# A change to a kernel

A Trainium2 kernel in raw Bass. Each change is traced through the code before it is run; then its result is given, and at the end why.

## The kernel

This version passes the check below. Parts that the changes do not touch are left out, as marked.

~~~python
from contextlib import ExitStack
import concourse.bass as bass
from concourse import mybir
F32 = mybir.dt.float32
I32 = mybir.dt.int32
U32 = mybir.dt.uint32
BF16 = mybir.dt.bfloat16
ALU = mybir.AluOpType
ACT = mybir.ActivationFunctionType
AX = mybir.AxisListType
ds = bass.ds
P = 128
# ... lines 13 to 19 left out
SEG = 10
TOPK = 3
# ... lines 22 to 25 left out
def model_kernel(nc, x, W_dt_t, b_dt, W_bc_t, A_log, D_param, gate_t, fc1_t, fc1_b, mult_t, fc2_t,
                 fc2_b, s_fc1_t, s_fc1_b, s_mult, s_fc2_t, s_fc2_b, out):
    NB, T, D = x.shape
    N = A_log.shape[1]
    E, F = mult_t.shape[1], mult_t.shape[0]
    FS = s_mult.shape[0]
    TOK = NB * T
    TILES = TOK // P
    KD = D // P
# ... lines 35 to 39 left out
    NORMS = -(-T // SEG)
    Q = 32
    GT = 4
    GROUPS = TILES // GT
# ... lines 44 to 52 left out
    with ExitStack() as ctx:
        def sb(name, shape, dt=F32):
            return ctx.enter_context(nc.sbuf_tensor(name, shape, dt))
        phase_sems = []
        phase_no = [0]
        def sem(name):
            phase_sems.append(nc.alloc_semaphore(f"{name}_of{phase_no[0]}"))
            return phase_sems[-1]
        passed = ctx.enter_context(nc.semaphore("passed"))
        def settle(eng):
            eng.sem_inc(passed, 1)
        def wait(eng, signal, count):
            if not isinstance(count, int) or count > 0:
                eng.wait_ge(signal, count)
        def rounds(eng, n, body):
            body(0)
            with eng.Fori(1, n) as i:
                body(i)
        def steps(eng, n, body, unroll):
            rounds = n // unroll
# ... lines 73 to 92 left out
        def sems(name, n=2):
            return [sem(f"{name}{i}") for i in range(n)]
        bank = ctx.enter_context(nc.psum_tensor("bank", [P, 8, 512], F32))
# ... lines 96 to 99 left out
        w1 = arena_dt[:, 0:KD * E * 2 * F].rearrange("p (k e f) -> p k (e f)", k=KD, e=E)
        w2 = arena_x[:, 0:KD * E * D].rearrange("p (k e f) -> p k (e f)", k=KD, e=E)
        b1 = arena_x[:, KD * E * D:KD * E * D + E * 2 * F]
        ident = sb("ident", [P, P])
        ones = sb("ones", [P, P])
        minus_half = sb("minus_half", [P, 1])
        half = sb("half", [P, 8])
        expert_no = sb("expert_no", [P, E])
# ... lines 108 to 114 stand in the diff
                return phase_sb(f"{name}_from{g0}", shape)
            sw1, sb1, sw2, sb2 = weights
            xm = [sb(f"xm{s}", [P, GT, D]) for s in range(2)]
# ... lines 118 to 120 left out
            sglu = [sb(f"sglu{s}", [P, KS, GN]) for s in range(2)]
            (xa_turned, xaT_made, gate_done, x_done, gelu_made, glu_made, o_done, bias_in, acc_made) = [sem(name) for name in (
# ... lines 123 to 147 left out
            def products(pe, weights_ready):
# ... lines 149 to 170 left out
                def fc2(j, s):
                    pe.wait_ge(glu_made, KS * (j + 1))
# ... lines 173 to 190 left out
            def copy_xT(act, j, s):
                act.wait_ge(xa_turned, j + 1)
                wait(act, x_done, KS * (j - 1))
                act.activation(xaT[s][:], bank[:, 4:6, :], ACT.Copy).then_inc(xaT_made, 1)
            def gelus(act, j, s):
                for i in range(KS):
# ... lines 197 to 200 left out
                    act.activation(sgel[i % 2][:], bank[:, 2 * (i % 2), :], ACT.Gelu,
                                   bias=sb1[:, KS + i:KS + i + 1]).then_inc(gelu_made, 1)
            def glu_part(dve, j, s, i):
# ... lines 204 to 208 left out
                dve.scalar_tensor_tensor(sglu[s][:, i, :], bank[:, 2 * (i % 2) + 1, :], sb1[:, i:i + 1],
                                         sgel[i % 2][:], ALU.add, ALU.mult).then_inc(glu_made, 1)
# ... lines 211 to 213 left out
            def add_out(dve, j, s):
                dve.wait_ge(xm_loaded[s], (j - s) * 8 + 16)
                dve.tensor_tensor(xm[s][:], xm[s][:], sb2[:].unsqueeze(1).to_broadcast([P, GT, D]), ALU.add)\
                   .then_inc(bias_in, 1)
                dve.wait_ge(bias_in, j + 1)
                for p in range(2):
                    dve.wait_ge(o_done, 2 * j + p + 1)
                    dve.tensor_tensor(xm[s][:, 2 * p:2 * p + 2, :], xm[s][:, 2 * p:2 * p + 2, :],
                                      bank[:, 6 + p, :].rearrange("p (i d) -> p i d", i=2), ALU.add)\
                       .then_inc(acc_made, 1)
# ... lines 224 to 226 left out
        with ExitStack() as part:
            def sb(name, shape, dt=F32):
                return part.enter_context(nc.sbuf_tensor(name, shape, dt))
# ... lines 230 to 237 left out
            def sb(name, shape, dt=F32):
                return weights_part.enter_context(nc.sbuf_tensor(name, shape, dt))
# ... lines 240 to 247 left out
            def sb(name, shape, dt=F32):
                return load_part.enter_context(nc.sbuf_tensor(name, shape, dt))
            CH = GT * P
# ... lines 251 to 260 left out
            c_loaded = sem("c_loaded")
            c_made = sem("c_made")
            c_a = sem("c_a")
            x_loaded, skip_stored = sems("x_loaded", 4), sems("skip_stored", 4)
            (projected, mag_made, e_made, l_made, pos_made, sp_made, top_made, rest_made, mid_made,
             parts_made, c_turned, c_kept) = [sem(n) for n in (
                 "projected", "mag_made", "e_made", "l_made", "pos_made", "sp_made", "top_made", "rest_made",
                 "mid_made", "parts_made", "c_turned", "c_kept")]
            tanh_made, dt_made, g_made = sem("tanh_made"), sem("dt_made"), sem("g_made")
            NG = 8
            GW = KD * TOK // NG
            (stats_made, aggregated, eps_added, rstd_made, xn_made, xn_turned, xT_written, dx_made,
             skip_made) = [sem(n) for n in (
                 "stats_made", "aggregated", "eps_added", "rstd_made", "xn_made", "xn_turned", "xT_written", "dx_made",
                 "skip_made")]
            with nc.Block() as block:
# ... lines 277 to 300 left out
                def _(pool):
# ... lines 302 to 304 left out
                    pool.memset(ones[:], 1.0).then_inc(c_made, 1)
# ... lines 306 to 320 left out
                    pool.tensor_copy(pick_c[:], pick_f[:, N:2 * N]).then_inc(c_made, 1)
                    def rstds(g, s):
# ... lines 323 to 325 left out
                        pool.tensor_scalar(rstd[s][:], meanvar[s][:, :, 1], EPS, None, ALU.add).then_inc(eps_added, 1)
# ... lines 327 to 329 left out
                    def add_skip(g, c):
                        pool.wait_ge(dx_made, g + 1)
                        pool.tensor_tensor(xin[c][:], xin[c][:], dx[c % 2][:], ALU.add).then_inc(skip_made, 1)
                    def add_log(j, s):
# ... lines 334 to 337 left out
                        pool.tensor_tensor(dt_j, dt_j, mag[s][:], ALU.add).then_inc(sp_made, 1)
# ... lines 339 to 350 left out
                def _(dve):
# ... lines 352 to 390 left out
                    def parts(j, s):
                        dve.wait_ge(mid_made, j + 1)
                        dve.wait_ge(rest_made, j + 1)
                        here = ds(j * CH, CH)
                        dve.tensor_copy(bc3[0:Q, here], top[s][0:Q, :]).then_inc(parts_made, 1)
                        dve.tensor_copy(bc3[Q:2 * Q, here], mid[s][Q:2 * Q, :]).then_inc(parts_made, 1)
# ... lines 397 to 426 left out
                    def finish(i):
# ... lines 428 to 433 left out
                        dve.tensor_tensor(x_i, x_i, part_i, ALU.mult).then_inc(g_made, 1)
# ... lines 435 to 437 left out
                def _(pe):
# ... lines 439 to 448 left out
                    def project(j, s):
                        here = ds(j * CH, CH)
# ... lines 451 to 526 left out
            def sb(name, shape, dt=F32):
                return fast_part.enter_context(nc.sbuf_tensor(name, shape, dt))
# ... lines 529 to 532 left out
            state = [sb(f"state{s}", [P, KD, T]) for s in range(2)]
            b_all = [[sb(f"b_all{s}_{hf}", [P, TH]) for hf in range(2)] for s in range(2)]
            sq = [sb(f"state_sq{s}", [P, KD, NORMS]) for s in range(2)]
            y_acc = [sb(f"y_acc{s}", [P, TB, D]) for s in range(2)]
            all_in = sb("all_in", [P, 1])
            tanh_made, decay_made, b_spread, b_copied, u_made = (
                sem("z_tanh"), sem("decay_made"), sem("b_spread"), sem("b_copied"), sem("u_made"))
            scanned, turned, y_added, sq_made, sq_summed = (
                sem("scanned"), sem("turned"), sem("y_added"), sem("sq_made"), sem("sq_summed"))
            norms_checked, bounds_clear, checked = sem("norms_checked"), sem("bounds_clear"), sem("checked")
            acc_loaded, acc_stored = sems("acc_loaded"), sems("acc_stored")
            UNITS = NB * N
            with nc.Block() as block:
                def units(eng, body):
                    def pair(it):
                        for bs in range(2):
                            for n in range(N):
                                body(it * 2 + bs, bs, n, it * (2 * N) + bs * N + n)
                    rounds(eng, NB // 2, pair)
# ... lines 552 to 557 stand in the diff
                            act.wait_ge(b_spread, 2 * j + hf + 1)
                            wait(act, u_made, 2 * (j - 2) + hf + 1)
                            act.activation(b_all[s][hf][:], bank[:, hf, :], ACT.Copy).then_inc(b_copied, 1)
                        wait(act, scanned, j - 1)
                        settle(act)
                        for k in range(KD):
                            last = act.activation(decay[s][:, k, :],
                                                  dtT4[:, k, ds(b, 1), :].rearrange("p o t -> p (o t)"),
                                                  ACT.Tanh, scale=a_neg[:, k, n:n + 1])
                        last.then_inc(tanh_made, 1)
# ... lines 568 to 582 stand in the diff
                            pool.wait_ge(b_copied, 2 * j + hf + 1)
                            if hf == 0:
                                wait(pool, turned, PAIRS * (j - 1))
                                wait(pool, sq_made, j - 1)
                            settle(pool)
                            pool.tensor_tensor(
# ... lines 589 to 598 stand in the diff
                        for hf in range(2):
                            wait(pe, b_copied, 2 * (j - 1) + hf + 1)
                            pe.matmul(bank[:, hf, :], pick[:, n, :],
                                      bc3v[:, ds(b, 1), hf * TH:(hf + 1) * TH].rearrange("r o t -> r (o t)"),
                                      start=True, stop=True).then_inc(b_spread, 1)
                    def turn(n, j):
                        s = n % 2
                        pe.wait_ge(scanned, j + 1)
                        for p in range(PAIRS):
                            wait(pe, y_added, PAIRS * (j - 1) + p + 1)
                            settle(pe)
# ... lines 610 to 615 left out
                    def add_squares(b, bs, n, j):
                        pe.wait_ge(sq_made, j + 1)
# ... lines 618 to 623 left out
                        last.then_inc(sq_summed, 1)
# ... lines 625 to 644 left out
                def _(dve):
                    dve.memset(in_bounds[:], 1.0).then_inc(bounds_clear, 1)
                    dve.wait_ge(bounds_clear, 1)
                    def check(b, bs):
                        dve.wait_ge(sq_summed, (b + 1) * N)
# ... lines 650 to 667 left out
                    def body(b, bs, n, j):
# ... lines 669 to 674 left out
                        last.then_inc(scanned, 1)
# ... lines 676 to 690 left out
                def _(sp):
# ... lines 692 to 697 left out
                    def store(b, bs):
                        sp.wait_ge(y_added, (b + 1) * (N * PAIRS))
# ... lines 700 to 714 left out
            with nc.If(rescaled > 0):
                nc.all_engine_barrier()
                scan_part = ExitStack()
                def sb(name, shape, dt=F32):
                    return scan_part.enter_context(nc.sbuf_tensor(name, shape, dt))
                W = R * NB
# ... lines 721 to 726 left out
                sq = sb("sq", [P, W])
# ... lines 728 to 731 left out
                z_made, tanh_z, dA_made, scanned = sems("z_made"), sems("tanh_z"), sems("dA_made"), sems("scanned")
                b_spread, c_spread, u_made, hc_made = sem("b_spread"), sem("c_spread"), sem("u_made"), sem("hc_made")
                decayed, h0_made, sq_made, sq_summed = sem("decayed"), sem("h0_made"), sem("sq_made"), sem("sq_summed")
                norm2_made, norm_made, eps_in, inv_made = sem("norm2_made"), sem("norm_made"), sem("eps_in"), sem("inv_made")
                scale_made, h0_in, dA_cut, y_made, last_kept = (sem("scale_made"), sem("h0_in"), sem("dA_cut"),
                                                                 sem("y_made"), sem("last_kept"))
                first_state, pick_made = sem("first_state"), sem("pick_made")
# ... lines 739 to 746 left out
                with nc.Block() as block:
                    def segments(eng, body):
                        def pair(it):
                            for s in range(2):
                                body(it, s, it * 2 + s, SEG)
# ... lines 752 to 754 left out
                    def _(pool):
                        def body(it, s, seg, L):
                            wait(pool, scanned[s], it)
# ... lines 758 to 777 left out
                    def _(pe):
                        def body(it, s, seg, L):
# ... lines 780 to 795 left out
                            pe.wait_ge(sq_made, seg + 1)
                            wait(pe, norm2_made, seg)
                            pe.matmul(bank[:, 4, 0:W], ones[:], sq[:], start=True, stop=True).then_inc(sq_summed, 1)
# ... lines 799 to 801 left out
                    def _(dve):
# ... lines 803 to 806 left out
                        def body(it, s, seg, L):
# ... lines 808 to 824 left out
                            dve.tensor_tensor(grid(t1), grid(h_last), d3[:, :, :, 0], ALU.mult).then_inc(decayed, 1)
                            dve.wait_ge(decayed, seg + 1)
                            dve.wait_ge(u_made, seg + 1)
                            dve.tensor_tensor(grid(h0), grid(t1), u3[:, :, :, 0], ALU.add).then_inc(h0_made, 1)
                            dve.memset(d3[:, :, :, 0], 0.0).then_inc(dA_cut, 1)
                            dve.wait_ge(h0_made, seg + 1)
                            dve.tensor_tensor(sq[:], h0[:], h0[:], ALU.mult).then_inc(sq_made, 1)
                            dve.wait_ge(sq_summed, seg + 1)
                            dve.tensor_reduce(norm2[:], bank[:, 4, 0:W].rearrange("p (r b) -> p b r", r=R), AX.X,
                                              ALU.add).then_inc(norm2_made, 1)
                            dve.wait_ge(norm_made, seg + 1)
                            dve.tensor_scalar(norm[:], norm[:], 1e-8, None, ALU.add).then_inc(eps_in, 1)
# ... lines 837 to 839 left out
                            dve.tensor_scalar(scale[:], scale[:], NORM_MAX, 1.0, ALU.mult, ALU.min).then_inc(scale_made, 1)
                            dve.wait_ge(scale_made, seg + 1)
                            dve.tensor_tensor(u3[:, :, :, 0], grid(h0), scale[:].unsqueeze(1).to_broadcast([P, R, NB]),
                                              ALU.mult).then_inc(h0_in, 1)
                            dve.wait_ge(h0_in, seg + 1)
                            dve.wait_ge(dA_cut, seg + 1)
                            dve.tensor_tensor_scan(h[:, 0:W * L], dA[s][:, 0:W * L], u[:, 0:W * L], 0.0, ALU.mult,
                                                   ALU.add).then_inc(scanned[s], 1)
                            dve.wait_ge(scanned[s], it + 1)
# ... lines 849 to 867 left out
                def sb(name, shape, dt=F32):
                    return turn_part.enter_context(nc.sbuf_tensor(name, shape, dt))
# ... lines 870 to 872 left out
                y_copied, y_turned, xs_loaded, x2_made, x2_stored = (
                    sem("y_copied"), sem("y_turned"), sem("xs_loaded"), sem("x2_made"), sem("x2_stored"))
                with nc.Block() as block:
# ... lines 876 to 900 left out
                    def _(dve):
                        def body(i):
# ... lines 903 to 905 left out
                            dve.tensor_tensor(x2[:], xs[:], bank[:, 0, 0:D], ALU.add).then_inc(x2_made, 1)
# ... lines 907 to 909 left out
        with ExitStack() as part:
            def sb(name, shape, dt=F32):
                return part.enter_context(nc.sbuf_tensor(name, shape, dt))
            weight = sb("weight", [P, TILES, TOPK])
# ... lines 914 to 920 left out
            def sb(name, shape, dt=F32):
                return route_part.enter_context(nc.sbuf_tensor(name, shape, dt))
# ... lines 923 to 929 left out
            logit = [sb(f"logit{s}", [P, GT, E + 1]) for s in range(2)]
            best = [sb(f"best{s}", [P, GT, 8]) for s in range(2)]
            best_at = [sb(f"best_at{s}", [P, GT, 8], U32) for s in range(2)]
            all_logits = sb("all_logits", [P, TILES, E])
            all_best = sb("all_best", [P, TILES, TOPK])
            best_f = sb("best_f", [P, TILES, TOPK])
# ... lines 936 to 939 left out
            gate_loaded, pad_made = sem("gate_loaded"), sem("pad_made")
            (st_made, ag_made, ep_made, rs_made, xn2_made, xn2_turned, xn2T_made, logit_done,
             logit_copied, best_made, at_made) = [sem(n) for n in (
# ... lines 943 to 945 left out
            kept, r_step, shift_made, exp_made = sem("kept"), sem("r_step"), sem("shift_made"), sem("exp_made")
            with nc.Block() as block:
                @block.sync
                def _(sp):
# ... lines 950 to 959 left out
                    for s in range(2):
                        store(GROUPS - 2 + s, s)
# ... lines 962 to 967 stand in the diff
                            pool.wait_ge(ag_made, g + 1)
                            wait(pool, xn2_made, g - 1)
                            settle(pool)
                            pool.tensor_scalar(rstd[s][:], meanvar[s][:, :, 1], EPS, None, ALU.add)\
                                .then_inc(ep_made, 1)
# ... lines 973 to 979 stand in the diff
                    def logits(g, s):
                        pe.wait_ge(xn2T_made, g + 1)
# ... lines 982 to 988 left out
                    def pair(it):
                        for s in range(2):
                            g = it * 2 + s
                            pe.wait_ge(xn2_made, g + 1)
                            wait(pe, xn2T_made, g - 1)
                            for i in range(GT):
                                for k in range(KD):
                                    at = (i % 2) * D + k * P
                                    last = pe.transpose(bank[:, 2 * s + i // 2, at:at + P],
                                                        xn2[s][:, i, k * P:(k + 1) * P], ident[:])
                            last.then_inc(xn2_turned, 1)
                            if not isinstance(g, int) or g > 0:
                                logits(g - 1, 1 - s)
# ... lines 1002 to 1004 left out
                def _(act):
                    act.preload_act_table_set("exp_and_others")
                    def pair(it):
                        for s in range(2):
                            g = it * 2 + s
                            act.wait_ge(xn2_turned, g + 1)
                            wait(act, logit_done, g - 1)
                            act.activation(xn2T[s][:], bank[:, 2 * s:2 * s + 2, :].rearrange("p b (i t) -> p (b i) t", t=D),
                                           ACT.Copy).then_inc(xn2T_made, 1)
# ... lines 1014 to 1018 left out
                def _(dve):
                    for s in range(2):
                        dve.memset(logit[s][:], -3.0e38).then_inc(pad_made, 1)
# ... lines 1022 to 1035 left out
                    def normalise(g, c):
# ... lines 1037 to 1042 left out
                        for i in range(GT):
                            last = dve.tensor_scalar(xn2[s][:, i, :], x2[c][:, i, :], meanvar[s][:, i, 0:1],
                                                     rstd[s][:, i:i + 1], ALU.subtract, ALU.mult)
                        last.then_inc(xn2_made, 1)
# ... lines 1047 to 1052 stand in the diff
                    def three_best(g, s):
                        dve.wait_ge(logit_copied, g + 1)
                        wait(dve, kept, g - 1)
# ... lines 1056 to 1071 stand in the diff
                        if not isinstance(g, int) or g + 1 < GROUPS:
                            measure(g + 1, (c + 1) % 4)
                        normalise(g, c)
# ... lines 1075 to 1088 stand in the diff
                        n[0] += 1
                        dve.wait_ge(r_step, n[0])
                    dve.wait_ge(kept, GROUPS)
                    dve.tensor_tensor(shifted[:], all_logits[:], all_best[:, :, 0:1].to_broadcast([P, TILES, E]),
                                      ALU.subtract).then_inc(shift_made, 1)
                    dve.tensor_tensor(ek[:], all_best[:], all_best[:, :, 0:1].to_broadcast([P, TILES, TOPK]),
                                      ALU.subtract).then_inc(shift_made, 1)
                    chain(dve.tensor_tensor(
                        chosen[:], expert_no[:].unsqueeze(1).unsqueeze(2).to_broadcast([P, TILES, TOPK, E]),
                        best_f[:].unsqueeze(3).to_broadcast([P, TILES, TOPK, E]), ALU.is_equal))
# ... lines 1099 to 1101 left out
                    chain(dve.tensor_tensor(ek[:], ek[:], z_sum[:].unsqueeze(2).to_broadcast([P, TILES, TOPK]),
                                            ALU.mult))
                    chain(dve.tensor_reduce(s_sum[:], ek[:], AX.X, ALU.add))
                    chain(dve.tensor_scalar(s_sum[:], s_sum[:], 1e-20, None, ALU.add))
                    chain(dve.reciprocal(s_sum[:], s_sum[:]))
                    chain(dve.tensor_tensor(weight[:], ek[:], s_sum[:].unsqueeze(2).to_broadcast([P, TILES, TOPK]),
                                            ALU.mult))
            route_part.close()
            end_phase()
            rank_part = ExitStack()
            def sb(name, shape, dt=F32):
# ... lines 1113 to 1118 stand in the diff
            step_i = sb("step_i", [P, TILES], I32)
            step_f = sb("step_f", [P, TILES])
            over = sb("over", [P, E, TILES])
# ... lines 1122 to 1129 left out
            before = sb("before", [P, P])
            before_clear, before_made = sem("before_clear"), sem("before_made")
            r_pool, r_dve, r_pe, cleared = sem("r_pool"), sem("r_dve"), sem("r_pe"), sem("cleared")
            HT = TILES // 2
            with nc.Block() as block:
                @block.sync
                def _(sp):
                    sp.wait_ge(r_pool, 6)
                    sp.dma_start(row_choice.rearrange("(p j) o -> p (j o)", p=P), unused[:]).then_inc(cleared, 16)
# ... lines 1139 to 1145 stand in the diff
                    pool.iota(step_i[:], pattern=[[P, TILES]], base=0, channel_multiplier=0).then_inc(r_pool, 1)
                    pool.iota(tno_i[:], pattern=[[1, XT]], base=0, channel_multiplier=0).then_inc(r_pool, 1)
                    pool.iota(unused_i[:], pattern=[[1, XT]], base=SLOTS * TOK, channel_multiplier=XT).then_inc(r_pool, 1)
# ... lines 1149 to 1153 left out
                def _(pe):
                    pe.wait_ge(before_made, 1)
                    pe.wait_ge(r_dve, 2)
                    for hf in range(2):
                        m = taken[:, hf * HT:(hf + 1) * HT, :].rearrange("p i e -> p (i e)")
                        pe.matmul(bank[:, hf, 0:HT * E], before[:], m, start=True, stop=True)
                        last = pe.matmul(bank[:, 2 + hf, 0:HT * E], ones[:], m, start=True, stop=True)
                    last.then_inc(r_pe, 1)
                @block.vector
                def _(dve):
                    n = [0]
                    def chain(ins):
                        ins.then_inc(r_dve, 1)
                        n[0] += 1
                        dve.wait_ge(r_dve, n[0])
# ... lines 1169 to 1180 stand in the diff
                    chain(dve.tensor_reduce(n_tiles[:], over[:], AX.X, ALU.add))
                    chain(dve.tensor_tensor_scan(tiles_to[:], ones[:, 0:E], n_tiles[:], 0.0, ALU.mult, ALU.add))
                    chain(dve.tensor_tensor(base[:], tiles_to[:], n_tiles[:], ALU.subtract))
                    chain(dve.tensor_scalar(base[:], base[:], float(P), None, ALU.mult))
                    for hf in range(2):
                        i0 = hf * HT
                        r = row_f[:, i0:i0 + HT, :]
                        chain(dve.tensor_tensor(r, so_far[:, :, i0:i0 + HT].rearrange("p e i -> p i e"),
                                                bank[:, 2 + hf, 0:HT * E].rearrange("p (i e) -> p i e", e=E),
# ... lines 1190 to 1206 left out
            def sb(name, shape, dt=F32):
                return part.enter_context(nc.sbuf_tensor(name, shape, dt))
# ... lines 1209 to 1212 left out
            def sb(name, shape, dt=F32):
                return shared_part.enter_context(nc.sbuf_tensor(name, shape, dt))
            sh = shared_expert(sb, shared_weights, 0, G1)
            sw1, sb1, sw2, sb2 = shared_weights
            smul = sb("smul", [P, KS])
            s_loaded, s_scaled = sem("s_loaded"), sem("s_scaled")
            wmul = sb("wmul", [P, KD, E])
            to_row = [sb(f"to_row{s}", [P, TOPK], I32) for s in range(2)]
            choice = [sb(f"choice{s}", [P, TOPK]) for s in range(2)]
            choice_i = sb("choice_i", [P, TILES, TOPK], I32)
# ... lines 1223 to 1231 stand in the diff
                    sh.load_xa(sp, 0, 0)
                    sp.dma_start(sw1[:], s_fc1_t.rearrange("(k p) f -> p k f", p=P)).then_inc(s_loaded, 16)
# ... lines 1234 to 1238 left out
                    def body(j, s):
                        sh.move(sp, j, s)
                    pairwise(sp, G1, body)
                    sh.move_last(sp)
                @block.gpsimd
                def _(pool):
# ... lines 1245 to 1249 left out
                    def pair(it):
                        for s in range(2):
                            wait(pool, c_sent[s], 48 * it)
                            pool.tensor_copy(to_row[s][:], row_i[:, ds(it * 2 + s, 1), :].rearrange("p o k -> p (o k)"))
                            pool.tensor_copy(choice[s][:], choice_all[:, ds(it * 2 + s, 1), :].rearrange("p o k -> p (o k)"))\
                                .then_inc(c_copied[s], 1)
                            pool.wait_ge(c_copied[s], it + 1)
                            settle(pool)
                            for k in range(TOPK):
                                pool.indirect_dma_start(
                                    out=row_choice, out_offset=bass.IndirectOffsetOnAxis(ap=to_row[s][:, k:k + 1], axis=0),
                                    in_=choice[s][:, k:k + 1], in_offset=None).then_inc(c_sent[s], 16)
# ... lines 1262 to 1271 left out
                def _(act):
# ... lines 1273 to 1276 left out
                    def load_part(j):
                        at1, at2 = ds(j * W1P, W1P), ds(j * W2P, W2P)
# ... lines 1279 to 1282 left out
                    sh.copy_xT(act, 0, 0)
                    act.wait_ge(s_loaded, 80)
                    act.dma_start(wmul[:], mult_t.rearrange("(k p) e -> p k e", p=P)).then_inc(w_loaded, 16)
# ... lines 1286 to 1291 stand in the diff
                    act.wait_ge(w_loaded, (4 * LOADS + 1) * 16)
                @block.vector
                def _(dve):
                    dve.wait_ge(s_loaded, 80)
                    dve.tensor_tensor(sw2[:], sw2[:], smul[:].unsqueeze(2).to_broadcast([P, KS, D]), ALU.mult)\
                       .then_inc(s_scaled, 1)
                    def body(j, s):
                        sh.glus(dve, j, s)
                        if not isinstance(j, int) or j > 0:
                            sh.add_out(dve, j - 1, 1 - s)
                    pairwise(dve, G1, body)
                    dve.wait_ge(w_loaded, (4 * LOADS + 1) * 16)
                    for k in range(KD):
                        rows_k = w2[:, k, :].rearrange("p (e d) -> p e d", e=E)
                        dve.tensor_tensor(rows_k, rows_k, wmul[:, k, :].unsqueeze(2).to_broadcast([P, E, D]),
                                          ALU.mult).then_inc(w_scaled, 1)
# ... lines 1308 to 1311 left out
            def sb(name, shape, dt=F32):
                return exp_part.enter_context(nc.sbuf_tensor(name, shape, dt))
# ... lines 1314 to 1327 left out
            ids_loaded, ids_turned, ids_made = sem("ids_loaded"), sem("ids_turned"), sem("ids_made")
            rt_made, slot_made = sem("rt_made"), sem("slot_made")
            xg_loaded, ye_stored = sems("xg_loaded", NB4), sems("ye_stored", NB4)
            (xg_turned, xgT_made, h_done, hid_made, gelu_made, glu_made, glu_turned, gluT_made, y_done,
             ye_made) = [sem(n) for n in ("xg_turned", "xgT_made", "h_done", "hid_made", "gelu_made", "glu_made",
                                          "glu_turned", "gluT_made", "ye_done", "ye_made")]
            with nc.Block() as block:
# ... lines 1335 to 1424 left out
                def _(act):
# ... lines 1426 to 1432 left out
                    def gelu(c, j):
# ... lines 1434 to 1436 left out
                        act.activation(act_g[s][:], hid[s][:, F:2 * F], ACT.Gelu).then_inc(gelu_made, 1)
# ... lines 1438 to 1452 left out
                def _(dve):
# ... lines 1454 to 1459 left out
                    def add_bias(c, j):
# ... lines 1461 to 1464 left out
                        dve.tensor_tensor(hid[s][:], bank[:, 2 + s, :], b1[:, ds(e_no * (2 * F), 2 * F)],
                                          ALU.add).then_inc(hid_made, 1)
                    def gate_glu(c, j):
# ... lines 1468 to 1471 left out
                        dve.tensor_tensor(glu[s][:], hid[s][:, 0:F], act_g[s][:], ALU.mult).then_inc(glu_made, 1)
# ... lines 1473 to 1491 left out
            def sb(name, shape, dt=F32):
                return part.enter_context(nc.sbuf_tensor(name, shape, dt))
            G2 = GROUPS - G1
            Y3, TT = GT * TOPK * D, GT * D
            y3 = [arena_x[:, s * Y3:(s + 1) * Y3].rearrange("p (i d) -> p i d", i=GT) for s in range(2)]
            total = [arena_dt[:, s * TT:(s + 1) * TT].rearrange("p (i d) -> p i d", i=GT) for s in range(2)]
            sh = shared_expert(sb, shared_weights, G1, G2)
            y3_loaded, total_loaded, stored = sems("y3_loaded"), sems("total_loaded"), sems("stored")
            summed = [sem(f"summed{k}") for k in range(TOPK)]
            with nc.Block() as block:
                @block.sync
                def _(sp):
                    def load(g, s):
                        wait(sp, summed[TOPK - 1], GT * (g - 1))
                        for i in range(GT):
                            choices = choice_out[ds((g * GT + i) * (P * SLOTS), P * SLOTS), :]
                            sp.dma_start(y3[s][:, i, :],
                                         choices.rearrange("(p k) d -> p (k d)", k=SLOTS)[:, 0:TOPK * D])\
                              .then_inc(y3_loaded[s], 16)
                        if not isinstance(g, int) or g > 1:
                            sp.wait_ge(stored[s], (g - s) * 8)
                        if isinstance(g, int) and g >= G1:
                            j = g - G1
                            sp.wait_ge(sh.stored[j % 2], 16 * (j // 2 + 1))
                        sp.dma_start(total[s], group_rows(x_mid, g)).then_inc(total_loaded[s], 16)
                    def store(g, s):
                        sp.wait_ge(summed[TOPK - 1], GT * (g + 1))
                        sp.dma_start(group_rows(out_rows, g), total[s]).then_inc(stored[s], 16)
# ... lines 1520 to 1539 left out
                def _(pe):
                    sh.products(pe, lambda: None)
                @block.scalar
                def _(act):
                    act.preload_act_table_set("gelu_and_others")
                    sh.copy_xT(act, 0, 0)
                    def body(j, s):
                        if not isinstance(j, int) or j + 1 < G2:
                            sh.copy_xT(act, j + 1, 1 - s)
                        sh.gelus(act, j, s)
# ... lines 1550 to 1583 stand in the diff
    from concourse import mybir as _mybir
    from concourse.bass_utils import run_bass_kernel_spmd
    a = {k: np.asarray(v) for k, v in inputs.items()}
    laid = {
        "x": a["L0_attn_x"],
        "W_dt_t": a["L0_attn_W_dt"].T,
        "b_dt": a["L0_attn_b_dt"],
        "W_bc_t": np.concatenate([a["L0_attn_W_B"], a["L0_attn_W_C"]], axis=0).T,
# ... lines 1592 to 1616 left out
~~~

## The check

Each version is built for the chip and then run in the instruction-level simulator with its race detector on. The run must end, and the outputs must be finite and agree with the reference within bounds. A version can fail by a data race, a semaphore race, a deadlock, NaN or inf, wrong values, a read of memory that it has not written, or a refusal by the build. The simulator fills memory that was never written with NaN and refuses most reads of bytes that still belong to an earlier tile.

## Change 1, to the kernel above

~~~diff
--- before.py
+++ after.py
@@ -108,7 +108,7 @@
         out_of_bounds = sb("out_of_bounds", [P, 1], I32)
         KS = FS // P
         GN = GT * P
-        G1 = 11
+        G1 = 10
         def shared_expert(phase_sb, weights, g0, n):
             sh = Memory()
             def sb(name, shape):
@@ -552,6 +552,11 @@
                 @block.scalar
                 def _(act):
                     act.preload_act_table_set("exp_and_others")
+                    def square(n, j):
+                        s = n % 2
+                        act.wait_ge(scanned, j + 1)
+                        wait(act, sq_summed, j - 1)
+                        act.activation(sq[s][:], state[s][:, :, 0:T:SEG], ACT.Square).then_inc(sq_made, 1)
                     def body(b, bs, n, j):
                         s = n % 2
                         for hf in range(2):
@@ -568,15 +573,12 @@
                         act.wait_ge(tanh_made, j + 1)
                         act.activation(decay[s][:], decay[s][:], ACT.Exp, scale=DA_HALF / SHARP)\
                            .then_inc(decay_made, 1)
+                        if not isinstance(j, int) or j > 0:
+                            square(n + N - 1, j - 1)
                     units(act, body)
+                    square(N - 1, UNITS - 1)
                 @block.gpsimd
                 def _(pool):
-                    def square(n, j):
-                        s = n % 2
-                        pool.wait_ge(scanned, j + 1)
-                        wait(pool, sq_summed, j - 1)
-                        at_norms = state[s][:, :, 0:T:SEG]
-                        pool.tensor_tensor(sq[s][:], at_norms, at_norms, ALU.mult).then_inc(sq_made, 1)
                     def body(b, bs, n, j):
                         s = n % 2
                         for hf in range(2):
@@ -589,10 +591,7 @@
                                 state[s][:, :, hf * TH:(hf + 1) * TH],
                                 gT[:, :, ds(b, 1), hf * TH:(hf + 1) * TH].rearrange("p k o t -> p k (o t)"),
                                 b_all[s][hf][:].unsqueeze(1).to_broadcast([P, KD, TH]), ALU.mult).then_inc(u_made, 1)
-                        if not isinstance(j, int) or j > 0:
-                            square(n + N - 1, j - 1)
                     units(pool, body)
-                    square(N - 1, UNITS - 1)
                 @block.tensor
                 def _(pe):
                     def spread(b, n, j):
@@ -962,6 +961,13 @@
                         sp.wait_ge(xn2_stored[s], 8 * GROUPS)
                 @block.gpsimd
                 def _(pool):
+                    def keep(g, s):
+                        pool.wait_ge(at_made, g + 1)
+                        settle(pool)
+                        here = ds(g * GT, GT)
+                        pool.tensor_copy(all_logits[:, here, :], logit[s][:, :, 0:E])
+                        pool.tensor_copy(all_best[:, here, :], best[s][:, :, 0:TOPK])
+                        pool.tensor_copy(best_f[:, here, :], best_at[s][:, :, 0:TOPK]).then_inc(kept, 1)
                     def pair(it):
                         for s in range(2):
                             g = it * 2 + s
@@ -973,7 +979,14 @@
                             pool.wait_ge(ep_made, g + 1)
                             pool.tensor_tensor(rstd[s][:], rstd[s][:], minus_half[:].to_broadcast([P, GT]),
                                                ALU.pow).then_inc(rs_made, 1)
-                    rounds(pool, GROUPS // 2, pair)
+                            if not isinstance(g, int) or g > 2:
+                                keep(g - 3, 1 - s)
+                    pair(0)
+                    pair(1)
+                    with pool.Fori(2, GROUPS // 2) as it:
+                        pair(it)
+                    for g in range(GROUPS - 3, GROUPS):
+                        keep(g, g % 2)
                 @block.tensor
                 def _(pe):
                     pe.wait_ge(gate_loaded, 16)
@@ -1047,6 +1060,7 @@
                     def copy_logits(g, s):
                         dve.wait_ge(logit_done, g + 1)
                         wait(dve, at_made, g - 1)
+                        wait(dve, kept, g - 1)
                         dve.tensor_copy(logit[s][:, :, 0:E],
                                         bank[:, 4 + s, 0:GT * E].rearrange("p (i e) -> p i e", e=E))\
                            .then_inc(logit_copied, 1)
@@ -1056,16 +1070,11 @@
                         settle(dve)
                         for i in range(GT):
                             dve.max(best[s][:, i, :], logit[s][:, i, :]).then_inc(best_made, 1)
-                        dve.tensor_copy(all_logits[:, ds(g * GT, GT), :], logit[s][:, :, 0:E])
                         dve.wait_ge(best_made, GT * (g + 1))
                         settle(dve)
                         for i in range(GT):
                             last = dve.max_index(best_at[s][:, i, :], best[s][:, i, :], logit[s][:, i, :])
                         last.then_inc(at_made, 1)
-                    def keep(g, s):
-                        dve.wait_ge(at_made, g + 1)
-                        dve.tensor_copy(all_best[:, ds(g * GT, GT), :], best[s][:, :, 0:TOPK])
-                        dve.tensor_copy(best_f[:, ds(g * GT, GT), :], best_at[s][:, :, 0:TOPK]).then_inc(kept, 1)
                     measure(0, 0)
                     def step(it, c, g):
                         s = c % 2
@@ -1075,14 +1084,11 @@
                         if not isinstance(g, int) or g > 1:
                             copy_logits(g - 2, s)
                             three_best(g - 2, s)
-                            keep(g - 2, s)
                     steps(dve, GROUPS, step, 4)
                     copy_logits(GROUPS - 2, 0)
                     three_best(GROUPS - 2, 0)
-                    keep(GROUPS - 2, 0)
                     copy_logits(GROUPS - 1, 1)
                     three_best(GROUPS - 1, 1)
-                    keep(GROUPS - 1, 1)
                     n = [0]
                     def chain(ins):
                         ins.then_inc(r_step, 1)
@@ -1113,6 +1119,9 @@
                 return rank_part.enter_context(nc.sbuf_tensor(name, shape, dt))
             taken = sb("taken", [P, TILES, E])
             so_far = sb("so_far", [P, E, TILES])
+            in_tile = sb("in_tile", [P, E, TILES])
+            goes_on = sb("goes_on", [P, E, TILES])
+            goes_on_made = sem("goes_on_made")
             row_f = sb("row_f", [P, TILES, E])
             one_row = sb("one_row", [P, TILES, E])
             picked = sb("picked", [P, TILES, TOPK])
@@ -1139,7 +1148,10 @@
                     sp.wait_ge(cleared, 16)
                 @block.gpsimd
                 def _(pool):
+                    pool.memset(goes_on[:], 1.0).then_inc(goes_on_made, 1)
                     pool.memset(before[:], 1.0).then_inc(before_clear, 1)
+                    pool.wait_ge(goes_on_made, 1)
+                    pool.memset(goes_on[:, :, 0:1], 0.0).then_inc(goes_on_made, 1)
                     pool.wait_ge(before_clear, 1)
                     pool.affine_select(out=before[:], in_=before[:], compare_op=ALU.is_gt, fill=0.0,
                                        base=0, pattern=[[1, P]], channel_multiplier=-1).then_inc(before_made, 1)
@@ -1169,12 +1181,13 @@
                     chain(dve.tensor_tensor(taken[:], chosen[:, :, 0, :], chosen[:, :, 1, :], ALU.add))
                     chain(dve.tensor_tensor(taken[:], taken[:], chosen[:, :, 2, :], ALU.add))
                     dve.wait_ge(r_pe, 1)
-                    for e in range(E):
-                        for hf in range(2):
-                            chain(dve.tensor_tensor_scan(
-                                so_far[:, e, hf * HT:(hf + 1) * HT], ones[:, 0:HT],
-                                bank[:, 2 + hf, 0:HT * E].rearrange("p (i e) -> p e i", e=E)[:, e, :],
-                                0.0 if hf == 0 else so_far[:, e, HT - 1:HT], ALU.mult, ALU.add))
+                    for hf in range(2):
+                        chain(dve.tensor_copy(in_tile[:, :, hf * HT:(hf + 1) * HT],
+                                              bank[:, 2 + hf, 0:HT * E].rearrange("p (i e) -> p e i", e=E)))
+                    dve.wait_ge(goes_on_made, 2)
+                    chain(dve.tensor_tensor_scan(so_far[:].rearrange("p e i -> p (e i)"),
+                                                 goes_on[:].rearrange("p e i -> p (e i)"),
+                                                 in_tile[:].rearrange("p e i -> p (e i)"), 0.0, ALU.mult, ALU.add))
                     dve.wait_ge(r_pool, 5)
                     chain(dve.tensor_tensor(over[:], so_far[:, :, TILES - 1:TILES].to_broadcast([P, E, TILES]),
                                             step_f[:].unsqueeze(1).to_broadcast([P, E, TILES]), ALU.is_gt))
@@ -1223,9 +1236,9 @@
             choice_all = sb("choice_all", [P, TILES, TOPK])
             c_made, c_copied, c_sent = sem("c_made"), sems("c_copied"), sems("c_sent")
             w_loaded, w_scaled = sem("w_loaded"), sem("w_scaled")
-            LOADS = G1 - 1
+            LOADS = max(n for n in range(1, G1) if E * D % n == 0)
             W1P, W2P = E * 2 * F // LOADS, E * D // LOADS
-            assert W1P * LOADS == E * 2 * F and W2P * LOADS == E * D
+            assert (G1 - 1) // 2 * 2 <= LOADS
             with nc.Block() as block:
                 @block.sync
                 def _(sp):
@@ -1286,6 +1299,7 @@
                     def body(j, s):
                         if not isinstance(j, int) or j + 1 < G1:
                             sh.copy_xT(act, j + 1, 1 - s)
+                        if not isinstance(j, int) or j < LOADS:
                             load_part(j)
                         sh.gelus(act, j, s)
                     pairwise(act, G1, body)
@@ -1550,34 +1564,35 @@
                     pairwise(act, G2, body)
                 @block.vector
                 def _(dve):
-                    def add_choices(t):
-                        g, i = t // GT, t % GT
-                        s = g % 2
-                        if i == 0:
-                            dve.wait_ge(total_loaded[s], (g - s) * 8 + 16)
-                            dve.wait_ge(y3_loaded[s], (g - s) * (8 * GT) + 16 * GT)
+                    def add_choices(tiles):
+                        for t in tiles:
+                            if t % GT == 0:
+                                g, s = t // GT, t // GT % 2
+                                dve.wait_ge(total_loaded[s], (g - s) * 8 + 16)
+                                dve.wait_ge(y3_loaded[s], (g - s) * (8 * GT) + 16 * GT)
                         for k in range(TOPK):
                             if k:
-                                dve.wait_ge(summed[k - 1], t + 1)
-                            dve.scalar_tensor_tensor(
-                                total[s][:, i, :], y3[s][:, i, k * D:(k + 1) * D], weight[:, t, k:k + 1],
-                                total[s][:, i, :], ALU.mult, ALU.add).then_inc(summed[k], 1)
+                                dve.wait_ge(summed[k - 1], tiles[-1] + 1)
+                            for t in tiles:
+                                s, i = t // GT % 2, t % GT
+                                dve.scalar_tensor_tensor(
+                                    total[s][:, i, :], y3[s][:, i, k * D:(k + 1) * D], weight[:, t, k:k + 1],
+                                    total[s][:, i, :], ALU.mult, ALU.add).then_inc(summed[k], 1)
                     LATE = 2
                     READY = TILES - GT
-                    quarters = G2 * KS - LATE
                     done = 0
                     for j in range(G2):
                         for i in range(KS):
                             sh.glu_part(dve, j, j % 2, i)
-                            if j > 0 and i == 1:
-                                sh.add_out(dve, j - 1, (j - 1) % 2)
-                            upto = max(0, j * KS + i + 1 - LATE) * READY // quarters
-                            for t in range(done, upto):
-                                add_choices(t)
+                            if j > 1 and i == 0:
+                                sh.add_out(dve, j - 2, j % 2)
+                            upto = max(0, j * KS + i + 1 - LATE) * READY // (G2 * KS - LATE)
+                            if upto > done:
+                                add_choices(range(done, upto))
                             done = upto
-                    sh.add_out(dve, G2 - 1, (G2 - 1) % 2)
-                    for t in range(done, TILES):
-                        add_choices(t)
+                    for j in (G2 - 2, G2 - 1):
+                        sh.add_out(dve, j, j % 2)
+                    add_choices(range(done, TILES))
 def kernel(**inputs):
     import numpy as np
     import concourse.bacc as bacc
~~~

### Trace

1. Hunks in order.
 - `G1` goes from 11 to 10, which also moves `G2 = GROUPS - G1`.
 - `square` moves from `pool` to `act` (`state`, `sq`, `scanned`, `sq_summed`, `sq_made`).
 - `keep` moves from `dve` to `pool` and now also copies `all_logits`. It lags by three groups, and `copy_logits` gains `wait(dve, kept, g - 1)`.
 - The rank phase gets `in_tile`, `goes_on`, `goes_on_made` and one scan instead of 2E.
 - `LOADS` becomes a divisor search, its assert changes, and `load_part` gains a guard.
 - In the last phase, `add_choices` takes a range of tiles. `add_out` goes from `j - 1` at `i == 1` to `j - 2` at `i == 0`, with the last two after the loops.

2. Sizes. `bank[:, 6 + p, :]` viewed as `i=2` by d gives D = 256. `hid[s]` added to one full bank gives 2F = 512. GROUPS is not printed; where numbers help, GROUPS = 16 and KS = 4 are used as an example, giving G2 = 6. The argument in step 8 is repeated in symbols.

3. `square` on `act`. In body j, ACT makes `decay` j, then runs `square(n + N - 1, j - 1)`, which waits `scanned >= j`. Can the scan of unit j-1 depend on something ACT has yet to issue?
 - It needs decay j-1 and u j-1. Decay j-1 was issued in body j-1.
 - The u write on `pool` waits `sq_made` up to j-2, that is square(j-3), issued in ACT body j-2. All of this lies earlier on ACT.
 - First trip: j = 0 skips the square, and j = 1 runs square 0 with no `sq_summed` wait.
 - Last: `square(N - 1, UNITS - 1)` after the loop.
 - `sq[s]` is rewritten only after `sq_summed >= j - 1`, so unit j-2 has been consumed.
 - `ACT.Square` reads SBUF and writes SBUF. The Trainium skill's ScalarE page says that cheap functions ride in every table set and that the compiler loads the set an activation needs.
 No cycle in the printed lines.

4. `keep` on `pool`.
 - `pair(0)` has g = 0, 1 and `pair(1)` has g = 2, 3. Only g = 3 passes `g > 2`, giving `keep(0, 0)`. A middle trip g = 6, s = 0 gives `keep(3, 1)`. The tail runs GROUPS-3 to GROUPS-1 with `g % 2`. Every group occurs once, with the right slot.
 - Cycle? DVE step g runs `copy_logits(g - 2)`, which waits `kept >= g - 3`, so keep(g-4). That keep sits in pool trip g-1, after an `rstd` whose `ag_made` comes from DVE step g-2. It needs at_made g-3, made in step g-2. It closes.
 - Overwrite of `logit[s]`, `best[s]` and `best_at[s]`: `copy_logits(g)` and `three_best(g)` wait `kept >= g - 1`, so group g-2 is copied.
 - The increment is only on the third pool copy. The GPSIMD page's warning concerns reads across cores; all three copies are partition-local, each core is FIFO, and completion needs all eight cores. All operands are in SBUF.
 - The final reads follow `dve.wait_ge(kept, GROUPS)`.

5. Rank scan.
 - `goes_on` is filled with 1, waited on, then `[:, :, 0:1]` is set to 0. DVE waits `goes_on_made` 2.
 - With `ALU.mult, ALU.add`, the state at i = 0 of each expert is 0 times the old state plus `in_tile`, so the sum restarts; later elements accumulate. This equals the removed pair of half scans.
 - `in_tile` halves are written by DVE from banks 2 and 3 after `r_pe`, each under `chain`. Two [E, TILES] fp32 buffers are small growth.
 Values agree.

6. `LOADS`. With G1 = 10 the candidates are 1 to 9. 256 is a multiple of 8, so 8 divides E*D. 9 would need 9 to divide E, and the old assert with LOADS 10 makes E a multiple of 5, so 8 is picked for any plausible E. E*2F = E*512 is also a multiple of 8, so no columns are dropped. The assert is 9 // 2 * 2 = 8 <= 8. The waits use `(4 * LOADS + 1) * 16` on both sides. `pairwise` is left out; the assert suits a peeled tail. Nothing printed goes wrong.

7. `add_choices(range)`. All first-tile loads are awaited up front. Then stage k waits `summed[k - 1] >= tiles[-1] + 1`, which covers every tile of the range, so the read of `total[s][:, i, :]` is ordered after the previous stage. A range crossing groups 2 and 3 uses slots 0 and 1 with separate waits. The arithmetic is sound.

8. Order of `add_out` against `add_choices`. The in-loop range ends at `upto = max(0, j * KS + i + 1 - LATE) * READY // (G2 * KS - LATE)`. At j = G2-1, i = KS-1 numerator and divisor cancel, so upto = READY = TILES - GT. Every tile of group GROUPS-2 is therefore processed inside the loops.
 - What does that group's `total` wait for? In `load`: `if isinstance(g, int) and g >= G1: j = g - G1` and `sp.wait_ge(sh.stored[j % 2], 16 * (j // 2 + 1))`, before `sp.dma_start(total[s], group_rows(x_mid, g)).then_inc(total_loaded[s], 16)`. For g = GROUPS-2, j = G2-2.
 - When is `add_out(G2 - 2)` issued? In-loop calls are `sh.add_out(dve, j - 2, j % 2)`, whose last argument is G2-3. `add_out(G2 - 2)` comes only from `for j in (G2 - 2, G2 - 1):` after the loops.

9. Example numbers, G2 = 6, READY = 60, divisor 22.
 - Group 13 (j = 3): tile 52 enters at q = 21, trip (5, 1), after add_out(3) at (5, 0). It closes.
 - Group 14 (j = 4): tile 56 needs upto >= 57; 21 * 60 // 22 = 57 at q = 22, trip (5, 2). DVE then waits `total_loaded[0] >= 14 * 8 + 16 = 128`.
 - SP's `load(14)` first needs `sh.stored[0] >= 48`, the third store on that semaphore, for j = 4. It stores `xm[0]`, whose final sum is add_out(4) with `acc_made` up to 10.
 - That add_out lies behind the blocked wait on the same DVE queue. The removed code issued add_out(j-1) at (5, 1), ahead of this point.

10. Could a hidden line break the cycle? The bodies of `move` and the SP loop are left out. The `isinstance(g, int)` test shows that groups from G1 on are meant to be unrolled with that wait. A store not waiting for `acc_made` would send `xm` before its sums, so the passing kernel must hold it. Neither escape fits the printed lines.

11. Weighing: steps 3 to 7 close. Step 8 gives a wait cycle on every schedule: DVE on `total_loaded`, SP on `sh.stored`, the store on `acc_made`, and `acc_made` on DVE. The forecast is a hang in the last phase.

Verdict before the run: it deadlocks (chance of passing: 4 in 100).

### Result

The version deadlocked.

~~~text
DeadlockException: Deadlock detected!
simulate(): machine quiescent with 5 timeline(s) still parked — deadlock:
  Core 0: DVE waits for SP, SP waits for PL, PL waits for DVE.
  The program has branches, so an instruction said to be still to come may never run.
  Core 0: DVE is stuck at I-13791 (EventSemaphore, just before kernel.py:1578): total_loaded0_of8 (Sem118) is 112 and must be >= 128. SP I-12917 (DMACopy, kernel.py:1530) would add 16, but SP is stuck at it.
  Core 0: SP is stuck at I-12917 (DMACopy, kernel.py:1530): sh_stored0_of8 (Sem114) is 32 and must be >= 48. PL I-12972 (DMACopy, kernel.py:136) would add 16, but PL is stuck at it.
  Core 0: PL is stuck at I-12972 (DMACopy, kernel.py:136): acc_made_of8 (Sem109) is 8 and must be >= 10. DVE I-13823 (TensorTensor, kernel.py:221) would add 1, but comes 24 instructions after I-13791, where DVE is stuck; 3 more instructions would add to it.
  Core 0: ACT is stuck at I-13855 (EventSemaphore, just after kernel.py:201): barrier_Pool_Activation_PE_DVE_SP_release (Sem97) is 0 and must be >= 1. PL I-13864 (EventSemaphore) would add 4, but comes 6 instructions after I-12972, where PL is stuck.
  Core 0: PE is stuck at I-13285 (EventSemaphore, just before kernel.py:177): glu_made_of8 (Sem106) is 23 and must be >= 24. DVE I-13807 (TensorScalarPtr, kernel.py:209) would add 1, but comes 12 instructions after I-13791, where DVE is stuck.
~~~

## Trying a fix

Step 8 found this cycle. The message fixes GROUPS = 16: `total_loaded0_of8` 112 of 128 is group 14, `sh_stored0_of8` 32 of 48 and `acc_made_of8` 8 of 10 are j = 4. In-loop tiles must stop before group GROUPS-2's `total`, keeping the new `add_out` lag.

~~~diff
--- before.py
+++ after.py
@@ -1580,5 +1580,5 @@
                                     total[s][:, i, :], ALU.mult, ALU.add).then_inc(summed[k], 1)
                     LATE = 2
-                    READY = TILES - GT
+                    READY = TILES - 2 * GT
                     done = 0
                     for j in range(G2):
~~~

READY becomes 56, so the loops end with group 13, whose `add_out(3)` is issued at (5, 0), before tile 52 at (5, 2). Tiles 56 to 63 follow both late `add_out` calls. Their range waits for groups 14 and 15 together; the `y3` load of group 15 needs only 56 sums, already made. The left-out SP order and wrong values that the hang hid are the remaining risks, both small. Chance of passing: 90 in 100.

The patched version passed the check.

In the patched code group 14 is summed only after `add_out(4)`, and the check passes; the patched version was not run on a chip. One number cures the fault and keeps the later `add_out`. It gives up overlap: group 14 leaves the loops, and its sums also wait for `add_out(5)` and for group 15's loads, which the wait cycle did not require.

## Why change 1 failed

The code decides the rule: a wait must not precede, on its own in-order queue, the instruction it transitively needs. In the passing kernel G2 is 5, so group 14 is j = 3, and `add_out(3)` at (4, 1) precedes tile 56 at (4, 3). A chip would hang too, since these are real semaphore waits.

The trace in hindsight. Steps 8 and 9 decided it, and they hold: `add_out(G2 - 2)` comes only after the loops, and tile 56 enters at trip (5, 2). Step 9's (5, 1) for the removed order holds with G2 = 6; in the passing kernel, with G2 = 5, the matching call is at (4, 1).

Step 2's GROUPS and KS were example values, which the message bears out. Step 10 inferred the store's `acc_made` wait, which stands in left-out lines; the message's PL entry confirms it. Step 6 rested on an unseen `pairwise` and a "plausible E". The patched version keeps what steps 3 to 7 examined and passed, which settles those parts for the simulator.

To carry over. When a change delays a producer on an in-order queue, follow each wait still issued earlier on that queue through the other engines' loads and stores, and check with real counts for the last trips that none needs the delayed instruction.
